# A change to a kernel

A Trainium2 kernel in raw Bass. Each change is traced through the code before it is run; then its result is given, and at the end why.

## The inputs

From the reference program:

~~~python
kernel_name = 'mk_gnn_resnorm_d2_gnn_r8_237d4e'
~~~

The reference program's inputs, by name, type and shape:

~~~text
x: float32 [6250, 128]
src: int32 [100000]
dst: int32 [100000]
edge_attr_3: float32 [100000, 3]
edge_weight: float32 [100000]
L0_gnn_W_lin: float32 [128, 128]
L0_gnn_Wf1: float32 [50, 128]
L0_gnn_bf1: float32 [128]
L0_gnn_Wf2: float32 [128, 128]
L0_gnn_bf2: float32 [128]
L0_gnn_Wm1: float32 [128, 128]
L0_gnn_bm1: float32 [128]
L0_gnn_Wm2: float32 [128, 128]
L0_gnn_bm2: float32 [128]
L1_gnn_W_up0: float32 [32, 32]
L1_gnn_W_up1: float32 [32, 32]
L1_gnn_mlp_w0: float32 [8, 64]
L1_gnn_mlp_b0: float32 [64]
L1_gnn_mlp_w1: float32 [64, 64]
L1_gnn_mlp_b1: float32 [64]
L1_gnn_mlp_w2: float32 [64, 128]
L1_gnn_mlp_b2: float32 [128]
L1_gnn_W_out0: float32 [64, 32]
L1_gnn_W_out1: float32 [64, 32]
~~~

## The kernel

This version passes the check below. Parts that the changes do not touch are left out, as marked.

~~~python
from contextlib import ExitStack
import itertools
import math
import numpy as np
import concourse.bass as bass
from concourse import mybir
F32 = mybir.dt.float32
BF16 = mybir.dt.bfloat16
I32 = mybir.dt.int32
I16 = mybir.dt.int16
ALU = mybir.AluOpType
ACT = mybir.ActivationFunctionType
AXES = mybir.AxisListType
P = 128
HALF_CHUNKS = 4
HALF = HALF_CHUNKS * P
SLOTS = 4
PAIR = 2 * HALF
WINDOW = 128
UNIT_TILES = 4
WIDE = 4
LOADS_AHEAD = 7
OUT_SLOTS = 6
LN_EPS = 1e-5
EXP_CAP = 40.0
RADIAL, CUTOFF = 50, 5.0
BESSEL = 8
MUL = 32
HIDDEN = 64
AVG_DEGREE = 16.0
SPREAD = 64
ROWS = RADIAL + BESSEL
FAR = 8.0
def padded_edges(edges):
    return -(-edges // (SLOTS * HALF)) * SLOTS * HALF
def pad_receiver(nodes):
    return -(-nodes // P) * P
class Counter:
    def __init__(self, eng=None, it=0, start=0):
        self.eng, self.it, self.known, self.start = eng, it, {}, start
    def value(self, scale, offset):
        if self.eng is None:
            return offset
        if (scale, offset) not in self.known:
            self.known[scale, offset] = self.eng.snap(self.it * scale + offset)
        return self.known[scale, offset]
class Half:
    def __init__(self, rel, count, counter=None):
        self.rel, self.count, self.counter = rel, count, counter or Counter()
        self.slot, self.pair_slot, self.parity = rel % SLOTS, rel // 2 % 2, rel % 2
    def real(self):
        return self.counter.eng is not None or 0 <= self.rel < self.count
    def before(self, k):
        return Half(self.rel - k, self.count, self.counter)
    def number(self, scale=1, plus=0):
        return self.counter.value(SLOTS * scale, self.rel * scale + plus)
    def upto(self, back=0):
        return self.counter.value(SLOTS, self.rel + 1 - back)
    def pair_upto(self, back=0):
        return self.counter.value(SLOTS // 2, self.rel // 2 + 1 - back)
    def pair(self):
        return self.counter.value(SLOTS // 2, self.rel // 2)
    def uses(self, scale, back=0):
        return self.counter.value(scale, (self.rel // SLOTS + 1 - back) * scale)
def wait(eng, sem, value):
    if not isinstance(value, int) or value > 0:
        eng.wait_ge(sem, value)
def all_halves(iterations, step, behind):
    count = iterations * SLOTS
    for n in range(count + behind):
        step(Half(n, count))
# ... lines 72 to 86 left out
    def __init__(self, rel, tiles, rows, counter=None):
        self.rel, self.tiles, self.rows, self.counter = rel, tiles, rows, counter or Counter()
        self.slot, self.wide_slot = rel % 2, rel % WIDE
        self.cols = tiles * P if rows == P else rows
    def upto(self, back=0):
        return self.counter.value(WIDE, self.rel + 1 - back)
    def uses(self, scale):
        return self.counter.value(scale, (self.rel // WIDE + 1) * scale)
    def tile(self, scale=1, plus=0):
        return self.counter.value(WIDE * UNIT_TILES * scale, self.rel * UNIT_TILES * scale + plus)
def fixed_unit(number, nodes):
    if number < 0 or number * UNIT_TILES * P >= nodes:
        return None
    left = nodes - number * UNIT_TILES * P
    tiles = min(UNIT_TILES, -(-left // P))
    assert tiles == 1 or left >= tiles * P
    return Unit(number, tiles, min(P, left))
# ... lines 104 to 116 left out
def each_unit(eng, nodes, step):
    def own(back):
        if back(0) is not None:
            step(back(0))
    for_units(eng, nodes, own, 0)
class Rows:
    def __init__(self, layer, engine, chunk, start, apart, rows, halves):
        self.layer, self.engine, self.chunk = layer, engine, chunk
        self.start, self.apart, self.rows = start, apart, rows
        self.first = start + apart + 2
        self.count = (halves - 2 - self.first) // apart + 1
        assert apart % 2 == 0 and apart // 2 * rows >= P
    def number(self, n):
        k, rest = divmod(n - self.first, self.apart)
        return k if rest == 0 and 0 <= k < self.count else None
    def iterations(self):
        return [(self.first + k * self.apart) // SLOTS for k in range(self.count)]
    def place(self, k):
        n = self.first + k * self.apart
        return n // 2, n % 2 * HALF + self.chunk * P
    def of_pair(self, n):
        k, rest = divmod(n - self.start, self.apart)
        if not 0 <= k < self.count:
            return None, range(0)
        return k, range(min(rest // 2 * self.rows, P), min((rest // 2 + 1) * self.rows, P))
def complete_after(edges, nodes, halves):
    whole = nodes // (UNIT_TILES * P)
    ends = [edges / HALF * math.sqrt((u + 1) * UNIT_TILES * P / nodes) for u in range(whole)]
    return [min(2 * math.ceil((e + 1.5) / 2), halves) for e in ends] + [halves]
def build(nc, x, src, dst, edge_attr, edge_weight, W_lin, Wf1, bf1, Wf2, bf2, Wm1, bm1, Wm2, bm2,
# ... lines 147 to 151 left out
    chunks = halves * HALF_CHUNKS
    pairs = halves // 2
    pair_chunks = PAIR // P
    tiles = -(-nodes // P)
# ... lines 156 to 165 left out
    row_halves = [Rows(0, "sp", 3, 16, 22, 12, halves),
                  Rows(0, "act", 2, 16, 32, 8, halves),
                  Rows(1, "sp", 3, 16, 18, 15, halves),
                  Rows(1, "act", 2, 16, 20, 13, halves)]
    assert chans == P and pairs <= P and all_windows % 2 == 0
    def sb(name, shape, dt=F32):
        return ctx.enter_context(nc.sbuf_tensor(name, shape, dt))
    def sem(name):
        return ctx.enter_context(nc.semaphore(name))
    def sems(name, n):
        return [sem(f"{name}{i}") for i in range(n)]
    h_dram = nc.dram_tensor("h_table", (nodes, P), F32).ap()
    v_dram = nc.dram_tensor("up_table", (nodes, P), F32).ap()
    near_dram = nc.dram_tensor("near_lengths", (halves, HALF), F32).ap()
    emb_dram = nc.dram_tensor("radial_embedding", (pairs, 2 * BESSEL, HALF), F32).ap()
# ... lines 181 to 207 left out
    neg_centers = sb("neg_centers", [P, 1])
    dst_f = sb("dst_f", [pairs, PAIR])
    fits_row = sb("fits_row", [pairs, 1])
    sorted_flag = sb("sorted_flag", [1, 1], I32)
    senders = sb("senders", [P, pairs, pair_chunks], I32)
    dstT = sb("dstT", [P, pairs, pair_chunks])
    relT = sb("relT", [P, pairs, pair_chunks])
    dirT = sb("dirT", [P, pairs, pair_chunks, 3])
    bases = sb("bases", [1, halves], I32)
    wt_space = sb("wt_space", [P, PAIR])
    wt_rows = wt_space[0:pairs, :]
    all_chunks = pairs * pair_chunks
    attr = scratch[0:pairs, 0:3 * PAIR]
    squares = scratch[:, 3 * PAIR:3 * PAIR + 3 * all_chunks]
    norm = wt_space[:, 0:all_chunks]
# ... lines 223 to 227 left out
    hid = sb("hid", [P, 2, HALF])
    src_i = sb("src_i", [pairs, PAIR], I32)
    dst_i = sb("dst_i", [pairs, PAIR], I32)
    msg = sb("msg", [P, 2, HALF_CHUNKS, 2 * P + MUL])
    dots = sb("dots", [P, 2, HALF_CHUNKS, 3, MUL])
# ... lines 233 to 237 left out
    msg_flat = msg[:, :, :, :].rearrange("p a b c -> p (a b c)")
    src_f, rel2 = msg_flat[0:pairs, 0:PAIR], msg_flat[0:pairs, PAIR:2 * PAIR]
    rel_f = rel2.rearrange("g (a b) -> g a b", b=HALF)
    def rows_of(like):
        return like[0:pairs, :, :].rearrange("p a b -> p (a b)")
    fits, beyond = rows_of(soft), rows_of(hid)
    unit_in = sb("unit_in", [P, WIDE, UNIT_TILES, P])
# ... lines 245 to 254 left out
    bank = [ctx.enter_context(nc.psum_tensor(f"bank{i}", [P, HALF], F32)) for i in range(8)]
# ... lines 256 to 284 left out
    def unit_sems(phase):
        by_dma = {"stored": sems(f"{phase}_stored", OUT_SLOTS)}
        return by_dma | {k: sem(f"{phase}_{k}") for k in
                         ("turned", "copied", "product", "ready")}
    def dense_sems(phase):
        return {k: sem(f"{phase}_{k}") for k in
                ("first", "capped", "soft_e", "soft_l", "hidden", "second", "stats", "moments",
                 "log", "inverse", "saved", "normed", "turned", "copied", "product")}
    def norm_sems(phase):
        return {k: sem(f"{phase}_{k}") for k in
                ("second", "stats", "moments", "log", "inverse", "saved")}
    table0 = unit_sems("tab0")
    dense0, dense0_any = dense_sems("den0"), dense_sems("any0")
    dense1, dense1_any = norm_sems("den1"), norm_sems("any1")
    s_rows, s_done, s_tiles = sem("s_rows"), sem("s_done"), sem("s_tiles")
    def edge_sems(layer):
        by_dma = {"r_in": sems(f"L{layer}_r_in", 2), "landed": sems(f"L{layer}_landed", SLOTS)}
        own = (("squared", "basis", "capped", "exped", "logged", "soft"),
               ("act1", "filt2", "act2", "dots", "scaled", "dot", "ways"))[layer]
        return by_dma | {k: sem(f"L{layer}_{k}") for k in
                         ("filt1", "filt", "msg", "window", "added") + own}
# ... lines 306 to 309 left out
    def stores_of(slot):
        return 16 * (last_unit // OUT_SLOTS + (slot <= last_unit % OUT_SLOTS))
    def ways_at(h):
        return h.rel - 8 if h.counter.eng is None and 8 <= h.rel < 8 + 14 else None
    def output_bank(u):
        return quads[0 if u is units[-1] else 7]
    def rows_of_layer(layer):
        return [r for r in row_halves if r.layer == layer]
    def chunks_by_rows(layer, n):
        return [r.chunk for r in rows_of_layer(layer) if r.number(n) is not None]
# ... lines 320 to 333 left out
    def early_at(n):
        return next((u for u in early if complete[u.rel] == n), None)
    def row_tile(u, t):
        return x_sb[0:u.rows, u.rel * UNIT_TILES + t, :]
    def unit_cols(u):
        return slice(u.rel * UNIT_TILES * P, u.rel * UNIT_TILES * P + u.cols)
    def table_rows(u):
        first = u.rel * UNIT_TILES * P
        return sums[0:u.rows, 1, first:first + u.tiles * P].rearrange("p (t c) -> p t c", c=P)
    dir_columns = dirT[:, :, :, :].rearrange("p g j c -> p (g j c)")
    block = ctx.enter_context(nc.Block())
    def at(start, size):
        return slice(start, start + size) if isinstance(start, int) else bass.ds(start, size)
    def by_chunk(tile_T, h):
        columns = tile_T[:, :, :].rearrange("p a b -> p (a b)")
        return columns[:, at(h.number(HALF_CHUNKS), HALF_CHUNKS)]
# ... lines 350 to 357 left out
        def constant(ins):
            made[0] += 1
            ins.then_inc(s_const, 1)
            pool.wait_ge(s_const, made[0])
# ... lines 362 to 390 left out
        def table_stored(sm):
            for s in range(OUT_SLOTS):
                pool.wait_ge(sm["stored"][s], stores_of(s))
# ... lines 394 to 414 left out
        def load_features(u):
            rows = x[unit_cols(u), :]
            sp.dma_start(x_sb[0:u.rows, u.rel * UNIT_TILES:u.rel * UNIT_TILES + u.tiles, :],
                         rows.rearrange("(t p) c -> p t c", p=u.rows)).then_inc(d_x[u.rel // 2], 16)
            if u.rel == 1:
                sp.dma_start(src_i[:], src.rearrange("(g e) -> g e", e=PAIR))\
                    .then_inc(d_rows[0], 16)
        def store_table(sm, table, u):
            wait(sp, sm["ready"], u.upto())
            rows = table[unit_cols(u), :]
            slot = u.rel % OUT_SLOTS
            sp.dma_start(rows.rearrange("(t p) c -> p t c", p=u.rows),
                         rows_out[slot][0:u.rows, 0:u.tiles, :]).then_inc(sm["stored"][slot], 16)
# ... lines 428 to 440 left out
        def load_bias():
            sp.wait_ge(s_weights, 1)
            for part in range(3):
                sp.dma_start(bias3[part:part + 1, :, :], bparts[:, part, :])\
                    .then_inc(d_bparts, 16)
# ... lines 446 to 512 left out
        def load_embedding(h):
            if h.parity:
                return
            g = h.pair_slot
            wait(sp, L1["filt1"], h.pair_upto(2))
            sp.dma_start(emb_in[:, g, :],
                         emb_dram[at(h.pair(), 1), :, :].rearrange("a k e -> (a k) e"))\
                .then_inc(L1["r_in"][g], 16)
        def store_units(some, ready, table, rows_of_unit, sem):
            for u in some:
                sp.wait_ge(ready, u.rel + 1)
                rows = table[unit_cols(u), :]
                sp.dma_start(rows.rearrange("(t p) c -> p t c", p=u.rows), rows_of_unit(u))\
                    .then_inc(sem, 16)
        def out_rows(u):
            return x_sb[0:u.rows, u.rel * UNIT_TILES:u.rel * UNIT_TILES + u.tiles, :]
# ... lines 529 to 540 left out
    def _(act):
# ... lines 542 to 547 left out
        def copy_turned(sm, u):
            wait(act, sm["turned"], u.upto())
            wait(act, sm["product"], u.upto(2))
            a.activation(unit_T[:, u.slot, 0:u.cols], bank[u.slot][:, 0:u.cols], ACT.Copy)\
                .then_inc(sm["copied"], 1)
        def copy_product(sm, u):
            wait(act, sm["product"], u.upto())
            slot = u.rel % OUT_SLOTS
            wait(act, sm["stored"][slot], u.rel // OUT_SLOTS * 16)
            a.activation(rows_out[slot][0:u.rows, 0:u.tiles, :],
                         quads[2 + u.slot][0:u.rows, 0:u.tiles, :], ACT.Copy)\
                .then_inc(sm["ready"], 1)
# ... lines 560 to 565 left out
        def number_windows():
            for q in range(2):
                a.activation(numbers[q], iota[:, :], ACT.Copy).then_inc(s_numbers, 1)
        act.wait_ge(s_const, 8)
        number_windows()
        def unit_soft_log(sm, u):
            wait(act, sm["capped"], u.upto())
            tile_ = unit_soft[u.slot][:, 0:u.cols]
            a.activation(tile_, tile_, ACT.Exp).then_inc(sm["soft_e"], 1)
            wait(act, sm["soft_e"], u.upto())
            a.activation(tile_, tile_, ACT.Ln, scale=0.5, bias=half_const[:, :])\
                .then_inc(sm["soft_l"], 1)
        def root(sm, u):
            rows, q = slice(0, u.rows), slice(0, u.tiles)
            wait(act, sm["moments"], u.upto())
            a.activation(inverse[rows, u.rel, q], mean_var[rows, u.rel, q, 1], ACT.Ln,
                         bias=eps[rows, :]).then_inc(sm["log"], 1)
            wait(act, sm["log"], u.upto())
            a.activation(inverse[rows, u.rel, q], inverse[rows, u.rel, q], ACT.Exp, scale=-0.5)\
                .then_inc(sm["inverse"], 1)
        def all_roots(sm):
            act.wait_ge(sm["moments"], len(units))
            a.activation(inverse_all[:, :, :], mean_var[:, :, :, 1], ACT.Ln, bias=eps[:, :])\
                .then_inc(sm["log"], 1)
            act.wait_ge(sm["log"], 1)
            a.activation(inverse_all[:, :, :], inverse_all[:, :, :], ACT.Exp, scale=-0.5)\
                .then_inc(sm["inverse"], 1)
# ... lines 593 to 602 left out
        def soft_log(sm, parity, n, cols_n, use):
            wait(act, sm["capped"], use)
            tile_ = soft[:, parity, 0:cols_n]
            a.activation(tile_, tile_, ACT.Exp).then_inc(sm[n[0]], 1)
            wait(act, sm[n[0]], use)
            a.activation(tile_, tile_, ACT.Ln, scale=0.5, bias=half_const[:, :])\
                .then_inc(sm[n[1]], 1)
# ... lines 610 to 659 left out
        for u in served[0]:
            unit_soft_log(dense0_any, u)
        for u in late:
            unit_soft_log(dense0, u)
        for u in served[1]:
            unit_soft_log(dense0_any, u)
        for u in late:
            root(dense0, u)
        for u in served[2]:
            unit_soft_log(dense0_any, u)
        all_roots(dense0_any)
        a.preload_act_table_set("silu_and_others")
        def layer1(h):
# ... lines 673 to 699 left out
    def _(pe):
# ... lines 701 to 705 left out
        def turn_rows(rows):
            if turns[0] >= 2:
                pe.wait_ge(s_turned, turns[0] - 1)
            for j, r in enumerate(rows):
                last = t_.transpose(quads[6 + turns[0] % 2][:, j, 0:pairs], r,
                                    ident[0:pairs, 0:pairs])
            last.then_inc(s_turn, 1)
            turns[0] += 1
        def turn_all(tile_rows):
            for j in range(0, pair_chunks, 4):
                turn_rows([tile_rows[:, (j + i) * P:(j + i + 1) * P] for i in range(4)])
        pe.wait_ge(s_wTc, 1)
        def turn_unit(sm, u):
            pe.wait_ge(d_x[u.rel // 2], 16 * min(2, len(units) - u.rel // 2 * 2))
            wait(pe, sm["copied"], u.upto(2))
            for t in range(u.tiles):
                last = t_.transpose(bank[u.slot][:, t * P:t * P + u.rows], row_tile(u, t),
                                    ident[0:u.rows, 0:u.rows])
            last.then_inc(sm["turned"], 1)
        def product_unit(sm, u, weight):
            wait(pe, sm["copied"], u.upto())
            wait(pe, sm["ready"], u.upto(2))
            for t in range(u.tiles):
                last = t_.matmul(quads[2 + u.slot][0:u.rows, t, :],
                                 unit_T[:, u.slot, t * P:t * P + u.rows], weight[:],
                                 start=True, stop=True)
            last.then_inc(sm["product"], 1)
# ... lines 733 to 744 left out
        pe.wait_ge(s_turned, 4)
        t_.matmul(bank[6][0:1, 0:1], fits_row[:], ones[0:pairs, :], start=True, stop=True)\
            .then_inc(s_flag, 1)
        def turn_ways(part):
            c, first = part // 2, part % 2 * 4
            if part == 0:
                pe.wait_ge(d_rows[3], 16)
            wait(pe, s_ways_copied, part)
            for j in range(first, first + 4):
                last = t_.transpose(quads[3][:, j - first, 0:pairs],
                                    attr[:, j * P * 3 + c:((j + 1) * P - 1) * 3 + c + 1:3],
                                    ident[0:pairs, 0:pairs])
            last.then_inc(s_ways_turned, 1)
        def bias_onto(out_bank, n_tiles, rows, which, start, stop):
            return t_.matmul(out_bank[0:rows, 0:n_tiles, :], ones_bf[0:3, 0:rows],
                             bias3[0:3, which:which + 1, :].broadcast_to([3, n_tiles, P]),
                             start=start, stop=stop, skip_group_check=True)
        def products(out_bank, n_tiles, rows, lhs, weight, start, stop):
            for j in range(n_tiles):
                last = t_.matmul(out_bank[0:rows, j, :], lhs(j), weight, start=start and j == 0,
                                 stop=stop and j == n_tiles - 1, skip_group_check=True)
            return last
# ... lines 767 to 794 left out
        def after(h, k):
            return Half(h.rel + k, h.count, h.counter)
# ... lines 797 to 810 left out
        def filter0(h):
            p = h.parity
            b = h.before(1)
            wait(pe, L0["msg"], b.upto())
            wait(pe, L0["soft"], h.upto())
            products(filtB[0], HALF_CHUNKS, P, lambda j: hid[:, p, j * P:(j + 1) * P],
                     Wf2_sb[:], True, False)
            bias_onto(filtB[0], HALF_CHUNKS, P, 0, False, True).then_inc(L0["filt"], 1)
        def hidden1(h):
            g = h.pair_slot
            wait(pe, L1["r_in"][g], h.uses(16))
            b = h.before(2)
            wait(pe, L1["act2"], b.pair_upto())
            t_.matmul(bank[0][:, :], w0_sb[:], emb_in[:, g, :], start=True, stop=True)\
                .then_inc(L1["filt1"], 1)
        def second1(h):
            g = h.pair_slot
            wait(pe, L1["act1"], h.pair_upto())
            t_.matmul(bank[0][:, :], w1_sb[:], h1[:, g, :], start=True, stop=True)\
                .then_inc(L1["filt2"], 1)
# ... lines 831 to 846 left out
        def first_unit(sm, u, out_bank):
            wait(pe, L0["added"], complete[u.rel] if sm is dense0 else halves)
            t_.matmul(out_bank[:, 0:u.cols], Wm1_sb[:], sums[:, 0, unit_cols(u)],
                      start=True, stop=True).then_inc(sm["first"], 1)
        def features(out_quads, u):
            t_.matmul(out_quads[0:u.rows, 0:u.tiles, :], ident[0:u.rows, 0:u.rows],
                      x_sb[0:u.rows, u.rel * UNIT_TILES:u.rel * UNIT_TILES + u.tiles, :],
                      start=True, stop=False, skip_group_check=True)
        def ahead_of_second(u, out_quads):
            features(out_quads, u)
            bias_onto(out_quads, u.tiles, u.rows, 1, False, False)
        def second_unit(sm, u, out_quads):
            wait(pe, sm["hidden"], u.upto())
            products(out_quads, u.tiles, u.rows,
                     lambda t: unit_hid[u.slot][:, t * P:t * P + u.rows], Wm2_sb[:], False, True)\
                .then_inc(sm["second"], 1)
        def turn_new(sm, u, out_bank):
            wait(pe, sm["normed"], u.upto())
            for t in range(u.tiles):
                last = t_.transpose(out_bank[:, t * P:t * P + u.rows], row_tile(u, t),
                                    ident[0:u.rows, 0:u.rows])
            last.then_inc(sm["turned"], 1)
        def turn_tiles(u, out_bank):
            for t in range(u.tiles):
                pe.wait_ge(s_tiles, t + 1)
                last = t_.transpose(out_bank[:, t * P:t * P + u.rows], row_tile(u, t),
                                    ident[0:u.rows, 0:u.rows])
            last.then_inc(dense0["turned"], 1)
# ... lines 875 to 881 left out
            last.then_inc(sm["product"], 1)
        def layer0(h):
            if ways_at(h) is not None and ways_at(h) < 6:
                turn_ways(ways_at(h))
            if h.parity == 0 and h.real():
                hidden0(h)
            b = h.before(5)
            if b.real():
                window_sums(L0, b, 1)
            b = h.before(3)
            if b.real():
                filter0(b)
            u = early_at(h.rel - 7)
            if u is not None:
                wait(pe, s_rows, u.upto(1))
                first_unit(dense0, u, bank[3])
            u = early_at(h.rel - 9)
            if u is not None:
                wait(pe, dense0["hidden"], u.upto())
                ahead_of_second(u, quads[3])
                second_unit(dense0, u, quads[3])
            u = early_at(h.rel - 11)
            if u is not None and u is not early[-1]:
                turn_new(dense0, u, bank[3])
            u = early_at(h.rel - 12)
            if u is not None and u is not early[-1]:
                up_unit(dense0, u, quads[3])
        def finish0():
            a, b, c = early[-1], late[0], late[1]
            turn_new(dense0, a, bank[3])
            first_unit(dense0, b, bank[0])
            first_unit(dense0, c, bank[1])
            up_unit(dense0, a, quads[3])
            ahead_of_second(b, quads[6])
            ahead_of_second(c, quads[7])
            second_unit(dense0, b, quads[6])
            second_unit(dense0, c, quads[7])
            turn_tiles(b, bank[0])
            turn_new(dense0, c, bank[1])
            up_unit(dense0, b, quads[6])
            up_unit(dense0, c, quads[7])
        def units_any():
            for u in units:
                first_unit(dense0_any, u, bank[0])
                ahead_of_second(u, quads[6])
                second_unit(dense0_any, u, quads[6])
                wait(pe, dense0_any["saved"], u.upto())
            for u in units:
                turn_new(dense0_any, u, bank[0])
                up_unit(dense0_any, u, quads[6])
                wait(pe, s_rows, u.upto())
        def output_unit(sm, u, out_quads):
            if sm is dense1_any:
                pe.wait_ge(L1["added"], halves)
            features(out_quads, u)
            wait(pe, L1["added"], complete[u.rel] if sm is dense1 else halves)
            pe.wait_ge(s_weights, 2)
            for t in range(u.tiles):
                first = (u.rel * UNIT_TILES + t) * P
                for k, w in enumerate((W_outA, W_outB)):
                    last = t_.matmul(out_quads[0:u.rows, t, :], sums[:, k, first:first + u.rows],
                                     w[:], start=False, stop=t == u.tiles - 1 and k == 1,
                                     skip_group_check=True)
            last.then_inc(sm["second"], 1)
        def outputs_any():
            for u in units:
                output_unit(dense1_any, u, quads[6])
                wait(pe, dense1_any["saved"], u.upto())
        def layer1(h):
            if h.parity == 0 and h.real():
                hidden1(h)
            b = h.before(1)
            if h.parity == 1 and b.real():
                second1(b)
            b = h.before(3)
            if b.parity == 0 and b.real():
                filter1(b)
            b = h.before(5)
            if b.real():
                window_sums(L1, b, 2)
            u = early_at(h.rel - 6)
            if u is not None:
                wait(pe, s_done, u.upto(1))
                output_unit(dense1, u, output_bank(u))
        def layer0_any(h):
            if ways_at(h) == 0:
                for part in range(6):
                    turn_ways(part)
            if h.parity == 0:
                hidden0(h)
            filter0(h)
            every_window(L0, every[0], h, 1)
        def layer1_any(h):
            if h.parity == 0:
                hidden1(h)
                second1(h)
                filter1(h)
            every_window(L1, every[1], h, 2)
        def tables_read(sm):
            pe.wait_ge(sm["ready"], last_unit + 1)
        tables_read(table0)
        pe.wait_ge(d_weights, 16 * 5)
        pe.wait_ge(d_bparts, 48)
        pe.wait_ge(s_flag, 2)
        flag = pe.value_load(sorted_flag[0:1, 0:1], min_val=0, max_val=1)
        with pe.If(flag):
            all_halves(iterations, layer0, 6)
            finish0()
        with pe.Else():
            pe.wait_ge(s_dve, 2)
            turn_all(dst_f[:, :])
            for_halves(pe, iterations, layer0_any, 0, range(2, 6))
            units_any()
        flag = pe.value_load(sorted_flag[0:1, 0:1], min_val=0, max_val=1)
        with pe.If(flag):
            all_halves(iterations, layer1, 5)
            wait(pe, s_done, len(early))
            for u in late:
                output_unit(dense1, u, output_bank(u))
        with pe.Else():
            for_halves(pe, iterations, layer1_any, 0)
            outputs_any()
    @block.vector
    def _(dve):
        v = nc.vector
        steps = [0]
        def then(ins):
            steps[0] += 1
            ins.then_inc(s_own, 1)
            dve.wait_ge(s_own, steps[0])
        turned = [0]
        def copy_turn(tile_T):
            for j in (0, 4):
                turned[0] += 1
                dve.wait_ge(s_turn, turned[0])
                v.tensor_copy(tile_T[:, :, j:j + 4].rearrange("p g j -> p j g"),
                              quads[6 + (turned[0] - 1) % 2][:, :, 0:pairs]).then_inc(s_turned, 1)
        for w_sb in (w0_sb, w1_sb, W_up_sb, W_outA, W_outB):
            last = v.memset(w_sb[:], 0.0)
        last.then_inc(s_blocks, 1)
        dve.wait_ge(d_rows[0], 16)
        v.tensor_copy(src_f, src_i[:]).then_inc(s_dve, 1)
        dve.wait_ge(d_rows[1], 16)
        v.tensor_copy(dst_f[:], dst_i[:]).then_inc(s_dve, 1)
        dve.wait_ge(s_dve, 2)
        d3 = dst_f[:, :].rearrange("g (a b) -> g a b", b=HALF)
        v.tensor_tensor(rel_f, d3, d3[:, :, 0:1].broadcast_to([pairs, 2, HALF]),
                        ALU.subtract).then_inc(s_dve, 1)
        dve.wait_ge(d_rows[2], 16)
        then(v.tensor_scalar(beyond, wt_rows, 1.0, FAR, ALU.is_gt, ALU.mult))
        v.scalar_tensor_tensor(out=wt_rows, in0=wt_rows, scalar=0.0, in1=beyond, op0=ALU.max,
                               op1=ALU.add).then_inc(s_near, 1)
        dve.wait_ge(s_const, 8)
        delta = np.float32(CUTOFF) / np.float32(RADIAL - 1)
        number = neg_centers
        then(v.tensor_scalar(pair_no[:], number[:], 0.0, None, ALU.add))
        then(v.tensor_scalar(pair_no[SPREAD:P, :], number[SPREAD:P, :], float(SPREAD), None,
                             ALU.add))
        then(v.tensor_scalar(is_radial[:], number[:], float(RADIAL), None, ALU.is_lt))
        then(v.tensor_scalar(is_bessel[:], number[:], float(RADIAL), None, ALU.is_ge))
        then(v.tensor_scalar(exp_bias[:], number[:], -float(RADIAL), -1.0 / (BESSEL - 1), ALU.add,
                             ALU.mult))
        then(v.tensor_tensor(exp_bias[:], exp_bias[:], is_bessel[:], ALU.mult))
        then(v.scalar_tensor_tensor(out=number[:], in0=number[:], scalar=-float(delta),
                                    in1=is_radial[:], op0=ALU.mult, op1=ALU.mult))
        then(v.tensor_tensor(neg_centers[:], number[:], exp_bias[:], ALU.add))
        then(v.tensor_scalar(exp_bias[:], is_bessel[:], 0.5 * math.log(BESSEL), None, ALU.mult))
        then(v.tensor_scalar(exp_scale[:], is_radial[:], -float(1.0 / (2.0 * delta * delta)), None,
                             ALU.mult))
        then(v.scalar_tensor_tensor(out=exp_scale[:], in0=is_bessel[:],
                                    scalar=-0.5 * (BESSEL - 1) ** 2, in1=exp_scale[:],
                                    op0=ALU.mult, op1=ALU.add))
        dve.wait_ge(d_bias, 16 * 9)
        then(v.tensor_scalar(bf1_s, bf1_c, -math.log(2.0), None, ALU.add))
        then(v.tensor_scalar(bm1_s, bm1_c, -math.log(2.0), None, ALU.add))
        b_all = brow[:, :, :].rearrange("a b c -> a (b c)")
        r_all = brest[:, :, :].rearrange("a b c -> a (b c)")
        then(v.tensor_copy(bparts[:, 0, :], b_all))
        then(v.tensor_tensor(r_all, b_all, bparts[:, 0, :], ALU.subtract))
        then(v.tensor_copy(bparts[:, 1, :], r_all))
        then(v.tensor_tensor(r_all, r_all, bparts[:, 1, :], ALU.subtract))
        v.tensor_copy(bparts[:, 2, :], r_all).then_inc(s_weights, 1)
        then(v.tensor_scalar(fits, rel2, 0.0, None, ALU.is_ge))
        then(v.scalar_tensor_tensor(out=fits, in0=rel2, scalar=float(WINDOW), in1=fits,
                                    op0=ALU.is_lt, op1=ALU.mult))
        then(v.scalar_tensor_tensor(out=fits, in0=dst_f[:], scalar=float(nodes), in1=fits,
                                    op0=ALU.is_ge, op1=ALU.max))
        copy_turn(senders)
        then(v.memset(mean_var[:, :, :, :], 1.0))
        then(v.tensor_scalar(lowest[:], pair_no[:], float(complete[0] // 2),
                             float(UNIT_TILES * P), ALU.is_ge, ALU.mult))
        for u in early[1:]:
            then(v.tensor_scalar(term[:], pair_no[:], float(complete[u.rel] // 2),
                                 float(UNIT_TILES * P), ALU.is_ge, ALU.mult))
            then(v.tensor_tensor(lowest[:], lowest[:], term[:], ALU.add))
        then(v.scalar_tensor_tensor(out=fits, in0=dst_f[:], scalar=lowest[0:pairs, :], in1=fits,
                                    op0=ALU.is_ge, op1=ALU.mult))
        v.tensor_reduce(fits_row[:], fits, AXES.X, ALU.min).then_inc(s_fits, 1)
        copy_turn(relT)
        dve.wait_ge(s_flag, 1)
        v.tensor_scalar(sorted_flag[:], bank[6][0:1, 0:1], pairs - 0.5, None, ALU.is_ge)\
            .then_inc(s_flag, 1)
        def one_hots(h, sm):
            p = h.parity
            b = h.before(2)
            wait(dve, sm["window"], b.upto())
            v.tensor_tensor(onehot[:, p],
                            by_chunk(relT, h).rearrange("p (j a) -> p j a", a=1)
                            .broadcast_to([P, HALF_CHUNKS, WINDOW]),
                            numbers[p].rearrange("p (a n) -> p a n", a=1)
                            .broadcast_to([P, HALF_CHUNKS, WINDOW]), ALU.is_equal)
        def add_window(sm, h, outputs, base):
            ps = winps[h.parity][:, :].rearrange("p (k n) -> p k n", n=WINDOW)
            wait(dve, sm["window"], h.upto())
            b = h.before(1)
            wait(dve, sm["added"], b.upto())
            here = sums[:, 0:outputs, at(base, WINDOW)]
            v.tensor_tensor(here, here, ps[:, 0:outputs, :], ALU.add).then_inc(sm["added"], 1)
        def cap0(h):
            p = h.parity
            b = h.before(2)
            wait(dve, L0["soft"], b.upto())
            wait(dve, L0["filt1"], h.upto())
            v.tensor_scalar(soft[:, p, :], filtA[h.slot][:, :], bf1_c, EXP_CAP, ALU.add, ALU.min)\
                .then_inc(L0["capped"], 1)
        def soft0(h):
            p = h.parity
            b = h.before(2)
            wait(dve, L0["filt"], b.upto())
            wait(dve, L0["logged"], h.upto())
            v.scalar_tensor_tensor(out=hid[:, p, :], in0=filtA[h.slot][:, :], scalar=bf1_s,
                                   in1=soft[:, p, :], op0=ALU.add, op1=ALU.max)\
                .then_inc(L0["soft"], 1)
        def rows_there(layer, sm, h):
            last = h.counter.start * SLOTS + h.rel
            fewer = sum(len(chunks_by_rows(layer, n)) for n in range(h.slot, last + 1, SLOTS))
            wait(dve, sm["landed"][h.slot],
                 h.counter.value(64, (h.rel // SLOTS + 1) * 64 - 16 * fewer))
            for r in rows_of_layer(layer):
                if h.counter.eng is None and r.number(h.rel) is not None:
                    wait(dve, s_placed[r], r.number(h.rel) + 1)
        def msg0(h):
            p = h.parity
            wait(dve, L0["filt"], h.upto())
            rows_there(0, L0, h)
            b = h.before(2)
            wait(dve, L0["window"], b.upto())
            v.tensor_tensor(msg[:, p, :, 0:P], filtB[0], sent[:, h.slot], ALU.mult)\
                .then_inc(L0["msg"], 1)
        def msg1(h):
            p = h.parity
            filt = filt1[h.slot].rearrange("p j (i m) -> p j i m", m=MUL)
            rows = sent[:, h.slot]
            vec = rows[:, :, MUL:].rearrange("p j (c m) -> p j c m", m=MUL)
            cube = [P, HALF_CHUNKS, 3, MUL]
            dirs = ways[p].rearrange("p j (c m) -> p j c m", m=1).broadcast_to(cube)
            v.tensor_copy(ways[p], dirT[:, :, :, :].rearrange("p a b c -> p (a b) c")
                          [:, at(h.number(HALF_CHUNKS), HALF_CHUNKS), :])\
                .then_inc(L1["ways"], 1)
            wait(dve, L1["ways"], h.upto())
            rows_there(1, L1, h)
            v.tensor_tensor(dots[:, p], vec, dirs, ALU.mult).then_inc(L1["dots"], 1)
            wait(dve, L1["filt"], h.upto())
            b = h.before(2)
            wait(dve, L1["window"], b.upto())
            scaled = msg[:, p, :, :].rearrange("p j (q m) -> p j q m", m=MUL)[:, :, 0:9:8, :]
            v.tensor_tensor(scaled, filt[:, :, 0:2, :],
                            rows[:, :, 0:MUL].rearrange("p j (a m) -> p j a m", a=1)
                            .broadcast_to([P, HALF_CHUNKS, 2, MUL]), ALU.mult)\
                .then_inc(L1["scaled"], 1)
            wait(dve, L1["dots"], h.upto())
            v.tensor_reduce(dot[:, p], dots[:, p].rearrange("p j c m -> p j m c"), AXES.X, ALU.add)\
                .then_inc(L1["dot"], 1)
            v.tensor_tensor(msg[:, p, :, MUL:P].rearrange("p j (c m) -> p j c m", m=MUL), vec,
                            filt[:, :, 2:3, :].broadcast_to(cube), ALU.mult)
            wait(dve, L1["scaled"], h.upto())
            v.tensor_tensor(msg[:, p, :, P + MUL:2 * P].rearrange("p j (c m) -> p j c m", m=MUL),
                            msg[:, p, :, 2 * P:].rearrange("p j (a m) -> p j a m", a=1)
                            .broadcast_to(cube), dirs, ALU.mult)
            wait(dve, L1["dot"], h.upto())
            v.tensor_tensor(msg[:, p, :, P:P + MUL], filt[:, :, 3, :], dot[:, p], ALU.mult)\
                .then_inc(L1["msg"], 1)
        def loop_layer(step, lag):
            def load_bases(first, n):
                if n <= 0:
                    return []
                _, values = nc.values_load_multi_w_load_instructions(
                    bases[0:1, at(first, n)], engines=[mybir.EngineType.DVE], min_val=0,
                    max_val=width - WINDOW, skip_runtime_bounds_check_because="receivers are nodes")
                return values
            count = iterations * SLOTS
            for first in range(-lag, count, SLOTS):
                values = load_bases(max(first, 0), min(first + SLOTS, count) - max(first, 0))
                for i in range(first, min(first + SLOTS, count)):
                    step(Half(i + lag, count), values[i - max(first, 0)] if i >= 0 else None)
        def copy_way(part):
            c, first = part // 2, part % 2 * 4
            dve.wait_ge(s_ways_turned, part + 1)
            v.tensor_copy(dirT[:, :, first:first + 4, c].rearrange("p g j -> p j g"),
                          quads[3][:, :, 0:pairs]).then_inc(s_ways_copied, 1)
        def lengths():
            dve.wait_ge(s_norm, 1)
            dve.wait_ge(d_near, 16)
            v.tensor_reduce(norm, squares.rearrange("p (e c) -> p e c", c=3), AXES.X, ALU.add)\
                .then_inc(s_norm, 1)
        def unit_directions():
            dve.wait_ge(s_norm, 3)
            then(v.tensor_scalar(norm, norm, 1e-12, None, ALU.add))
            some = all_chunks // 2
            for first in (0, some):
                then(v.reciprocal(bank[3][:, 0:some], norm[:, first:first + some]))
                three = dir_columns[:, 3 * first:3 * (first + some)]\
                    .rearrange("p (e c) -> p e c", c=3)
                then(v.tensor_tensor(three, three,
                                     bank[3][:, 0:some].rearrange("p (e a) -> p e a", a=1)
                                     .broadcast_to([P, some, 3]), ALU.mult))
        def output_weights():
            dve.wait_ge(d_up, 16 * 21)
            out_scale = 1.0 / (math.sqrt(2 * MUL) * AVG_DEGREE)
            root3 = math.sqrt(3.0)
            for k, w_sb in enumerate((W_outA, W_outB)):
                v.tensor_scalar(w_sb[0:MUL, 0:MUL], W_out_in[0:MUL, k, :], out_scale, None,
                                ALU.mult)
                for c in range(3):
                    cs = slice(MUL * (c + 1), MUL * (c + 2))
                    last = v.tensor_scalar(w_sb[cs, MUL + c:P:3], W_out_in[cs, k, :],
                                           out_scale * (root3 if k else 1.0), None, ALU.mult)
            last.then_inc(s_weights, 1)
        def cap_unit(sm, u, source):
            wait(dve, sm["first"], u.upto())
            v.tensor_scalar(unit_soft[u.slot][:, 0:u.cols], source[:, 0:u.cols], bm1_c, EXP_CAP,
                            ALU.add, ALU.min).then_inc(sm["capped"], 1)
        def max_unit(sm, u, source):
            wait(dve, sm["soft_l"], u.upto())
            wait(dve, sm["second"], u.upto(2))
            v.scalar_tensor_tensor(out=unit_hid[u.slot][:, 0:u.cols], in0=source[:, 0:u.cols],
                                   scalar=bm1_s, in1=unit_soft[u.slot][:, 0:u.cols], op0=ALU.add,
                                   op1=ALU.max).then_inc(sm["hidden"], 1)
        def statistics(sm, u, source):
            rows = slice(0, u.rows)
            wait(dve, sm["second"], u.upto())
            for t in range(u.tiles):
                last = v.bn_stats(stats[rows, u.slot, t, :], source[rows, t, :])
            last.then_inc(sm["stats"], 1)
            wait(dve, sm["stats"], u.upto())
            for t in range(u.tiles):
                last = v.bn_aggr(mean_var[rows, u.rel, t, :], stats[rows, u.slot, t, :])
            last.then_inc(sm["moments"], 1)
        def normalise(u, source, scales, signal):
            rows = slice(0, u.rows)
            for t in range(u.tiles):
                last = v.tensor_scalar(row_tile(u, t), source(t), mean_var[rows, u.rel, t, 0:1],
                                       scales[rows, u.rel, t:t + 1], ALU.subtract, ALU.mult)
            last.then_inc(signal, 1)
        def normed_unit(u, source):
            wait(dve, dense0["inverse"], u.upto())
            normalise(u, lambda t: source[0:u.rows, t, :], inverse, dense0["normed"])
        def copy_turned(sm, u, source):
            wait(dve, sm["turned"], u.upto())
            wait(dve, sm["product"], u.upto(2))
            v.tensor_copy(unit_T[:, u.slot, 0:u.cols], source[:, 0:u.cols]).then_inc(sm["copied"], 1)
        def copy_rows(sm, u, source):
            wait(dve, sm["product"], u.upto())
            v.tensor_scalar(table_rows(u), source[0:u.rows, 0:u.tiles, :], 1.0 / math.sqrt(MUL),
                            None, ALU.mult).then_inc(s_rows, 1)
        def clear_sums(u):
            end = width if u is units[-1] else u.rel * UNIT_TILES * P + u.cols
            v.memset(sums[:, 0, u.rel * UNIT_TILES * P:end], 0.0)
        def save_unit(sm, u, source):
            v.tensor_copy(x_sb[0:u.rows, u.rel * UNIT_TILES:u.rel * UNIT_TILES + u.tiles, :],
                          source[0:u.rows, 0:u.tiles, :]).then_inc(sm["saved"], 1)
        def finish0():
            a, b, c = early[-1], late[0], late[1]
            copy_turned(dense0, a, bank[3])
            dve.wait_ge(dense0_any["soft_l"], len(served[0]))
            cap_unit(dense0, b, bank[0])
            cap_unit(dense0, c, bank[1])
            copy_rows(dense0, a, quads[3])
            max_unit(dense0, b, bank[0])
            max_unit(dense0, c, bank[1])
            dve.wait_ge(dense0["hidden"], len(units))
            for u in served[1] + served[2]:
                dve.sem_inc(dense0_any["capped"], 1)
            statistics(dense0, b, quads[6])
            statistics(dense0, c, quads[7])
            dve.wait_ge(dense0["inverse"], b.rel + 1)
            for t in range(b.tiles):
                v.tensor_scalar(row_tile(b, t), quads[6][0:b.rows, t, :],
                                mean_var[0:b.rows, b.rel, t, 0:1], inverse[0:b.rows, b.rel, t:t + 1],
                                ALU.subtract, ALU.mult).then_inc(s_tiles, 1)
            dve.sem_inc(dense0["normed"], 1)
            normed_unit(c, quads[7])
            copy_turned(dense0, b, bank[0])
            copy_turned(dense0, c, bank[1])
            copy_rows(dense0, b, quads[6])
            copy_rows(dense0, c, quads[7])
            for u in units:
                dve.sem_inc(dense0_any["moments"], 1)
            for u in late:
                clear_sums(u)
        def units_any():
            output_weights()
            dve.wait_ge(dense0["soft_l"], len(early))
            dve.wait_ge(dense0["inverse"], len(early))
            for u in units:
                cap_unit(dense0_any, u, bank[0])
                max_unit(dense0_any, u, bank[0])
                if u is served[0][-1]:
                    for _ in late:
                        dve.sem_inc(dense0["capped"], 1)
                    dve.wait_ge(dense0["soft_l"], len(units))
                if u is served[1][-1]:
                    for _ in late:
                        dve.sem_inc(dense0["moments"], 1)
                    dve.wait_ge(dense0["inverse"], len(units))
                statistics(dense0_any, u, quads[6])
                save_unit(dense0_any, u, quads[6])
            dve.wait_ge(dense0_any["inverse"], 1)
            for u in units:
                dve.wait_ge(dense0_any["saved"], len(units))
                normalise(u, lambda t: row_tile(u, t), inverse_all, dense0_any["normed"])
                copy_turned(dense0_any, u, bank[0])
                copy_rows(dense0_any, u, quads[6])
                clear_sums(u)
        def done_unit(u, source):
            wait(dve, dense1["inverse"], u.upto())
            normalise(u, lambda t: source[0:u.rows, t, :], inverse, s_done)
        def outputs_any():
            dve.wait_ge(dense1["inverse"], len(units))
            for u in units:
                statistics(dense1_any, u, quads[6])
                save_unit(dense1_any, u, quads[6])
            dve.wait_ge(dense1_any["inverse"], 1)
            dve.wait_ge(dense1_any["saved"], len(units))
            for u in units:
                normalise(u, lambda t: row_tile(u, t), inverse_all, s_done)
        def layer0(h, base):
            if ways_at(h) is not None and 1 <= ways_at(h) < 7:
                copy_way(ways_at(h) - 1)
            if ways_at(h) == 9:
                lengths()
            if ways_at(h) == 12:
                unit_directions()
            if h.rel == 24:
                output_weights()
            b1, b2, b4, b6 = (h.before(i) for i in (1, 2, 4, 6))
            if b1.real():
                cap0(b1)
            if b4.real():
                one_hots(b4, L0)
                msg0(b4)
            if b6.real():
                add_window(L0, b6, 1, base)
            if b2.real():
                soft0(b2)
            u = early_at(h.rel - 8)
            if u is not None:
                cap_unit(dense0, u, bank[3])
            u = early_at(h.rel - 9)
            if u is not None:
                assert h.rel < halves + 3
                max_unit(dense0, u, bank[3])
                clear_sums(u)
            if h.rel == halves + 3:
                for u in served[0]:
                    dve.sem_inc(dense0_any["capped"], 1)
            u = early_at(h.rel - 10)
            if u is not None:
                statistics(dense0, u, quads[3])
            u = early_at(h.rel - 11)
            if u is not None:
                normed_unit(u, quads[3])
            u = early_at(h.rel - 12)
            if u is not None and u is not early[-1]:
                copy_turned(dense0, u, bank[3])
            u = early_at(h.rel - 13)
            if u is not None and u is not early[-1]:
                copy_rows(dense0, u, quads[3])
        def layer1(h, base):
            b4, b6 = h.before(4), h.before(6)
            if b6.real():
                add_window(L1, b6, 2, base)
            if b4.real():
                one_hots(b4, L1)
                msg1(b4)
            u = early_at(h.rel - 7)
            if u is not None:
                statistics(dense1, u, output_bank(u))
            u = early_at(h.rel - 9)
            if u is not None:
                done_unit(u, output_bank(u))
        def finish1():
            for u in late:
                statistics(dense1, u, output_bank(u))
            for u in late:
                done_unit(u, output_bank(u))
            for u in units:
                dve.sem_inc(dense1_any["moments"], 1)
        def every_window(sm, ev, h, outputs):
            first = h.number(all_windows // 2)
            targets = by_chunk(dstT, h)
            def hots(i, q):
                lo = i * (2 * WINDOW) + (q - 2) * WINDOW
                v.tensor_tensor(onehot[:, q],
                                targets.rearrange("p (j a) -> p j a", a=1)
                                .broadcast_to([P, HALF_CHUNKS, WINDOW]),
                                windows_iota[:, bass.ds(lo, WINDOW)]
                                .rearrange("p (a n) -> p a n", a=1)
                                .broadcast_to([P, HALF_CHUNKS, WINDOW]), ALU.is_equal)\
                    .then_inc(ev["onehot"][q], 1)
            with dve.Fori(1, all_windows // 2 + 1) as i:
                use = dve.snap(i + first)
                more = dve.snap(use + 1)
                for q in range(2):
                    dve.wait_ge(ev["window"][q], use)
                    hots(i, q)
                for q in range(2):
                    ps = winps[q][:, :].rearrange("p (k n) -> p k n", n=WINDOW)
                    here = sums[:, 0:outputs, bass.ds(i * (2 * WINDOW) + (q - 2) * WINDOW, WINDOW)]
                    dve.wait_ge(ev["window"][q], more)
                    v.tensor_tensor(here, here, ps[:, 0:outputs, :], ALU.add)\
                        .then_inc(ev["added"][q], 1)
            dve.sem_inc(sm["window"], 1)
            dve.wait_ge(ev["added"][1], h.number(all_windows // 2, all_windows // 2 + 1))
            dve.sem_inc(sm["added"], 1)
        def layer0_any(h):
            if ways_at(h) == 0:
                for part in range(6):
                    copy_way(part)
            if ways_at(h) == 7:
                lengths()
            if ways_at(h) == 13:
                unit_directions()
            cap0(h)
            soft0(h)
            msg0(h)
            every_window(L0, every[0], h, 1)
        def layer1_any(h):
            msg1(h)
            every_window(L1, every[1], h, 2)
        dve.wait_ge(d_bases, 16)
        dve.wait_ge(s_flag, 2)
        flag = dve.value_load(sorted_flag[0:1, 0:1], min_val=0, max_val=1)
        dve.wait_ge(s_numbers, 2)
        dve.wait_ge(s_cleared, 1 - (-width // HALF))
        own_steps = steps[0]
        with dve.If(flag):
            loop_layer(layer0, 6)
            finish0()
        with dve.Else():
            steps[0] = own_steps
            copy_turn(dstT)
            for k in range(all_windows):
                last = v.tensor_scalar(windows_iota[:, k * WINDOW:(k + 1) * WINDOW], iota[:],
                                       float(k * WINDOW), None, ALU.add)
            then(last)
            for u in early:
                dve.sem_inc(dense0["capped"], 1)
                dve.sem_inc(dense0["moments"], 1)
            for q in range(2):
                dve.sem_inc(every[0]["window"][q], 1)
                dve.sem_inc(every[0]["added"][q], 1)
            for_halves(dve, iterations, layer0_any, 0,
                       itertools.chain(range(2, 6), *(r.iterations() for r in rows_of_layer(0))))
            units_any()
        dve.wait_ge(s_table, 16 * len(units))
        v.memset(sums[:, 1, :], 0.0)
        dve.wait_ge(dense0_any["inverse"], 1)
        flag = dve.value_load(sorted_flag[0:1, 0:1], min_val=0, max_val=1)
        with dve.If(flag):
            loop_layer(layer1, 6)
            finish1()
        with dve.Else():
            for u in units:
                dve.sem_inc(dense1["moments"], 1)
            for q in range(2):
                dve.sem_inc(every[1]["window"][q], 1)
                dve.sem_inc(every[1]["added"][q], 1)
            for_halves(dve, iterations, layer1_any, 0,
                       itertools.chain(*(r.iterations() for r in rows_of_layer(1))))
            outputs_any()
def kernel(**inputs):
    import concourse.bacc as bacc
    from concourse.bass_utils import run_bass_kernel_spmd
    x = np.ascontiguousarray(inputs["x"])
    nodes = x.shape[0]
    edges = inputs["src"].shape[0]
    more = padded_edges(edges) - edges
    arrays = {"x": x}
    for name, fill in (("src", 0), ("dst", pad_receiver(nodes)), ("edge_attr_3", 0),
                       ("edge_weight", 0)):
        a = np.asarray(inputs[name])
        tail = np.full((more,) + a.shape[1:], fill, a.dtype)
        arrays[name] = np.ascontiguousarray(np.concatenate([a, tail]))
    for name in ("L0_gnn_W_lin", "L0_gnn_Wf1", "L0_gnn_bf1", "L0_gnn_Wf2", "L0_gnn_bf2",
                 "L0_gnn_Wm1", "L0_gnn_bm1", "L0_gnn_Wm2", "L0_gnn_bm2", "L1_gnn_W_up0",
                 "L1_gnn_W_up1", "L1_gnn_mlp_w0", "L1_gnn_mlp_b0", "L1_gnn_mlp_w1",
                 "L1_gnn_mlp_b1", "L1_gnn_mlp_w2", "L1_gnn_mlp_b2", "L1_gnn_W_out0",
                 "L1_gnn_W_out1"):
        arrays[name] = np.ascontiguousarray(inputs[name])
    nc = bacc.Bacc("TRN2", target_bir_lowering=False, num_devices=1)
    args = [nc.dram_tensor(f"in_{k}", a.shape, mybir.dt.from_np(a.dtype), kind="ExternalInput").ap()
            for k, a in arrays.items()]
    args.append(nc.dram_tensor("out", x.shape, F32, kind="ExternalOutput").ap())
    with ExitStack() as ctx:
        build(nc, *args, ctx)
    r = run_bass_kernel_spmd(nc, [{f"in_{k}": a for k, a in arrays.items()}], core_ids=[0])
    return r.results[0]["out"]
~~~

## The check

Each version is built for the chip and then run in the instruction-level simulator with its race detector on. The run must end, and the outputs must be finite and agree with the reference within bounds. A version can fail by a data race, a semaphore race, a deadlock, NaN or inf, wrong values, a read of memory that it has not written, or a refusal by the build. The simulator fills memory that was never written with NaN and refuses most reads of bytes that still belong to an earlier tile.

## Change 1, to the kernel above

~~~diff
--- before.py
+++ after.py
@@ -1079,7 +1079,7 @@
         v.tensor_reduce(fits_row[:], fits, AXES.X, ALU.min).then_inc(s_fits, 1)
         copy_turn(relT)
         dve.wait_ge(s_flag, 1)
-        v.tensor_scalar(sorted_flag[:], bank[6][0:1, 0:1], pairs - 0.5, None, ALU.is_ge)\
+        v.tensor_scalar(sorted_flag[:], bank[6][0:1, 0:1], pairs + 0.5, None, ALU.is_ge)\
             .then_inc(s_flag, 1)
         def one_hots(h, sm):
             p = h.parity
~~~

### Trace

1. The diff has one hunk. The threshold of the `is_ge` that writes `sorted_flag` goes from `pairs - 0.5` to `pairs + 0.5`. It reads PSUM `bank[6][0:1, 0:1]`, writes `sorted_flag` ([1, 1], I32) and increments `s_flag`. Operands, shapes and semaphores stay the same. The value feeds every `value_load(sorted_flag...)` and its `If`/`Else`.

2. What range can the compared value take? PE runs `t_.matmul(bank[6][0:1, 0:1], fits_row[:], ones[0:pairs, :], start=True, stop=True)`, the sum of `fits_row` over `pairs` partitions, taking `ones` as 1.0 (its writer is left out). `fits_row` is a `min` over `fits`. `fits` is built from `is_ge` and `is_lt` results joined by `mult` and `max`, so each element is 0 or 1. The sum lies in 0..`pairs`. With `pairs` = 64 as an example, 64 >= 63.5 gave 1 and 64 >= 64.5 gives 0. The flag is now 0 on every input.

3. Legality and ordering of the changed line: the immediate is still an fp32 constant, and `dve.wait_ge(s_flag, 1)` still precedes the PSUM read. `.then_inc(s_flag, 1)` brings the count to 2, which `pe.wait_ge(s_flag, 2)` and `dve.wait_ge(s_flag, 2)` need before `value_load`. The value 0 lies within `min_val=0, max_val=1`. Both arms were built before, so the build sees nothing new.

4. If the drawn edges did not fit, the flag was already 0 and nothing changes. The input generator is left out, so the `Else` arms are traced as newly live.

5. Does `turn_all(dst_f)` collide on banks 6 and 7, taking `quads[k]` as a view of `bank[k]`? `pair_chunks` = 1024/128 = 8, so each `turn_all` makes two turns. DVE has copied `senders` (turns 1, 2) and `relT` (3, 4). In the `Else` arm `turns[0]` is 4: wait `s_turned` >= 3, write `quads[6]`. Then `turns[0]` is 5: wait `s_turned` >= 4, write `quads[7]`. DVE `copy_turn(dstT)` waits `s_turn` >= 5 and reads `quads[6 + 4 % 2]`, then >= 6 and reads `quads[7]`. The indices match. The flag read of bank 6 is finished, since PE passed `s_flag` >= 2. `dst_f` is covered by `pe.wait_ge(s_dve, 2)`.

6. `s_own`: `steps[0] = own_steps` resets the build-time count to its value at the branch, so `then(last)` after the `windows_iota` writes waits for the count the run reaches.

7. Can ScalarE's unbranched tail hang? It runs `served[0]` on `dense0_any`, `late` on `dense0`, `served[1]`, `root` for `late`, `served[2]`, `all_roots`. In `units_any`, DVE does `cap_unit` and `max_unit` per unit. After `served[0][-1]` it raises `dense0["capped"]` once per late unit and waits `soft_l` >= `len(units)`. The early increments were posted at the top of the arm, so the total is early plus late. After `served[1][-1]` the same happens for `moments` and `inverse`. The orders interlock. The stand-in `root` reads `mean_var`, written by `v.memset(mean_var..., 1.0)` ahead of the branch, so Ln sees finite values.

8. `units_any` on PE: `first_unit` waits `L0["added"]` >= `halves` and writes `bank[0]`. Unit u+1 overwrites it only after `wait(pe, dense0_any["saved"], u.upto())`, and `second_unit` had waited `hidden`, the last reader of `bank[0]`. `save_unit` reads `quads[6]` after `statistics` waited `second`. Second loop: `turn_new` waits `normed`, `copy_turned` waits `turned`, `copy_rows` waits `product`, and PE waits `s_rows` before the next unit. `all_roots` needs `moments` = `len(units)`, one from each `statistics` call.

9. `every_window` on DVE, with W = `all_windows // 2` and both semaphores preset to 1. Half 0, i = 1: `use` = 1 is met by the preset, `more` = 2 needs PE's first window. At i = W, `more` = W+1, and `added[1]` reaches W+1, equal to `h.number(W, W + 1)` at half 0. Half 1, i = 1: `use` = W+1, already met, ending at 2W+1. The last half n ends at (n+1)W+1. `lo` runs from 0 to (2W-1)·128, covering every window. `sums` slices within one half are disjoint, and the `added[1]` wait separates halves.

10. Layer 1: `dense1["moments"]` is preset per unit. `output_unit` waits `L1["added"]` >= `halves` before `features` writes `quads[6]`, and `s_weights` >= 2 comes from `output_weights()` in `units_any`. `normalise` raises `s_done` once per unit.

11. PE's `every_window`, `for_halves`, `hidden0`, `filter1`, `up_unit`, the ScalarE layers and the Pool and SP code are left out.

12. The change forces a general path that matches `dstT` against every window and needs no sorted input. No printed count or bank use fails. The riskiest newly live access is the `quads[6]` transpose after the flag read, closed by `pe.wait_ge(s_flag, 2)`. A fault in unprinted lines or a longer run timing out remains possible. The forecast is a pass.

Verdict before the run: it passes the check (chance of passing: 82 in 100).

### Result

The version failed with a data race.

~~~text
RaceCondition: Single-core race (core 0)
WRITE(unit_in) without proper synchronization with prior op READ(unit_in) which is DVE instruction #20333, but this WRITE is only synchronized with DVE instructions through #20332.
Prior Instruction I-57173 : DVE TensorScalarPtr wait:S[any0_soft_l]>=2 out=[dt.float32@unit_in_set+1536:[[2048, 128], [1, 512]]] in=[dt.float32@bank0_set:[[512, 128], [1, 512]], dt.float32@cols_set+3:[[6, 128], [1, 1]], dt.float32@unit_in_set+512:[[2048, 128], [1, 512]]] op0=AluOpType.add reverse0=False op1=AluOpType.max reverse1=False apply_transpose=False is_tensor_scalar_addr=False is_scalar_tensor_tensor=True is_tensor_tensor_scan=False negate_second_output=False  update:S[any0_hidden]++1
Current Instruction I-28023 : ACT Activation wait:S[den0_capped]>=12 out=[dt.float32@unit_in_set+512:[[2048, 128], [1, 512]]] in=[dt.float32@unit_in_set+512:[[2048, 128], [1, 512]], 0, 1, 0] func=ActivationFunctionType.Exp  update:S[den0_soft_e]++1
~~~

## Trying a fix

The prior access in the message is DVE's `max_unit`, waiting `any0_soft_l` >= 2 and reading `unit_in_set+512`. Its `u.upto()` is 2, so it serves unit 1. The current one is ScalarE's stand-in Exp in `unit_soft_log(dense0, u)`, waiting `den0_capped` >= 12 and rewriting the same 512 columns. In `units_any`, unit 1 is likely `served[0][-1]`: right after issuing that `max_unit`, DVE raises `dense0["capped"]` for each `late` unit. `dve.sem_inc` does not await the read's completion, and nothing else orders Exp after it. Change 1 made this arm live. The repair can put those increments behind `dense0_any["hidden"]`, which `max_unit` raises on completion. `finish0` waits `dense0["hidden"]` before its own stand-ins. The `moments` increments need no such wait: the `late` entries of `mean_var` are likely not rewritten until after the `inverse` wait.

~~~diff
--- before.py
+++ after.py
@@ -1288,4 +1288,5 @@
                 max_unit(dense0_any, u, bank[0])
                 if u is served[0][-1]:
+                    dve.wait_ge(dense0_any["hidden"], u.rel + 1)
                     for _ in late:
                         dve.sem_inc(dense0["capped"], 1)
~~~

The wait reaches `u.rel + 1` only when the last `max_unit` has completed, and the increments that free Exp come after it, so both slots of `unit_soft` are read first. No deadlock follows: ScalarE serves `served[0]` before `late`, and PE's `second_unit` for this unit is not needed for this count. No count changes. The remaining risk is a later fault in the newly live arms, such as layer 1, which this race stopped from running. Chance of passing: 80 in 100.

The patched version passed the check.

The run confirms that waiting on `dense0_any["hidden"]` removes the race and that no other checked fault stands behind it; the patched version was not run on a chip. The patch cures the fault and keeps the forced general path. It gives up only the overlap of this `max_unit` with the stand-in Exp. That `served[0][-1]` is unit 1, and the remark on `moments`, rest on left-out lines.

## Why change 1 failed

The Trainium skill, "PSUM — Partial Sum Buffer", states that semaphore operations run on the sequencer, which waits only for earlier instructions to be dispatched, not completed. An increment attached to the engine instruction fires on its completion; a bare one after it does not, unless a wait or a drain stands in between. The lines were in the passing kernel too, but its flag was 1, so the `Else` arm never ran. By the same rule nothing orders the pair on a chip either, where `unit_hid` could be built from half-overwritten values; not run.

The trace in hindsight. Step 7 stood on the faulty lines and asked only "Can ScalarE's unbranched tail hang?". It concluded "The orders interlock", counting increments and never asking which buffers the released instruction writes. It checked the stand-in `root` for finite input but skipped the stand-in `unit_soft_log`, whose `a.activation(tile_, tile_, ACT.Exp)` writes `unit_soft[u.slot]` in place. With `slot = rel % 2` and two consecutive late units (`late[0], late[1]`), both slots are covered, so one hits the tile that `max_unit` was just issued to read. The wait on `dense0["hidden"]` ahead of the same kind of increments in `finish0`, absent in `units_any`, showed the gap.

Step 12's "No printed count or bank use fails" left SBUF reuse out, and the step named the wrong riskiest access. The counts in steps 5, 8 and 9 hold, and the patched version passes with them unchanged.

To carry over. When a change makes a dormant branch live, check every bare `sem_inc` in it: list what the released engine then reads and writes. Confirm that each earlier conflicting access is known to be complete before the `sem_inc`, by a wait on its own completion increment or on one that is ordered after it, or by an explicit drain, or that the released engine itself waits for it.
